# A change to a kernel

A Trainium2 kernel in Tile for eight cores. Each change is traced through the code before it is run; then its result is given, and at the end why.

## The inputs

From the reference program:

~~~python
kernel_name = 'mk_xattn_ffn_d1_seqx_r8_d59c8d'
~~~

The reference program's inputs, by name, type and shape, before any split over the cores:

~~~text
x: bfloat16 [64, 64, 256]
ctx_1024: bfloat16 [64, 64, 128]
fside_BxSx2_0: bfloat16 [64, 64, 2]
L0_xattn_Wq: bfloat16 [256, 256]
L0_xattn_Wkv: bfloat16 [128, 512]
L0_xattn_Wout: bfloat16 [256, 256]
L0_xattn_bout: bfloat16 [256]
L0_ffn_Wg: bfloat16 [8, 256]
L0_ffn_W1: bfloat16 [8, 176, 256]
L0_ffn_W2: bfloat16 [8, 176, 256]
L0_ffn_W3: bfloat16 [8, 256, 176]
~~~

## The kernel

This version passes the check below. Lines that stand in the diff are not repeated here, as marked.

~~~python
import math
import ml_dtypes
import numpy as np
import concourse.bass as bass
import concourse.tile as tile
from concourse import mybir
BF = mybir.dt.bfloat16
F32 = mybir.dt.float32
I32 = mybir.dt.int32
ACT = mybir.ActivationFunctionType
ALU = mybir.AluOpType
AX = mybir.AxisListType
NT = 4
D = 256
HF = 1408
# ... lines 16 to 22 stand in the diff
        "x": (A, None, None),
        "ctx_1024": (A, None, None),
        "fside_BxSx2_0": (A, None, None),
    }
def kernel(tc, ins, outs):
    nc = tc.nc
    V, S, T, G = nc.vector, nc.scalar, nc.tensor, nc.gpsimd
    out = outs[0][:].flatten_outer_dims()
    x = ins["x"][:].flatten_outer_dims()
    ctx = ins["ctx_1024"][:].flatten_outer_dims()
    pos = ins["fside_BxSx2_0"][:].flatten_outer_dims()
    Wq, Wkv, Wout = ins["L0_xattn_Wq"][:], ins["L0_xattn_Wkv"][:], ins["L0_xattn_Wout"][:]
    bout = ins["L0_xattn_bout"][:]
    Wg = ins["L0_ffn_Wg"][:]
    W1 = ins["L0_ffn_W1"][:].flatten_outer_dims()
    W2 = ins["L0_ffn_W2"][:].flatten_outer_dims()
    W3 = ins["L0_ffn_W3"][:]
    bf = ml_dtypes.bfloat16
    cst = np.zeros((128, 136), bf)
    cst[:, :128] = np.eye(128).astype(bf)
    mk = np.zeros((128, 4), np.float32)
    for p in range(128):
        c = (p // 8) % 4
        mk[p, c // 2] = 1.0
        mk[p, 2 + c % 2] = 1.0
    cst[:, 128:136] = mk.view(bf)
    cst_d = nc.inline_tensor(cst, name="cst_tab")
    with tc.sbuf_pool(name="sb", bufs=1) as sb, \
            tc.sbuf_pool(name="wk", bufs=4) as wk, \
            tc.psum_pool(name="psK", bufs=2) as psK, \
            tc.psum_pool(name="psH", bufs=1) as psH, \
# ... lines 54 to 64 stand in the diff
        pos_t = sb.tile([128, NT, 2], BF, name="pos_t")
        SP.dma_start(out=pos_t[:], in_=pos.rearrange("(n p) d -> p n d", p=128))
        wkv_t = sb.tile([128, 512], BF, name="wkv_t")
        S.dma_start(out=wkv_t[:], in_=Wkv)
        ctxT = sb.tile([128, NT * 128], BF, name="ctxT")
        SP.dma_start_transpose(out=ctxT[:], in_=ctx)
        wq_t = sb.tile([128, 2, D], BF, name="wq_t")
        S.dma_start(out=wq_t[:], in_=Wq.rearrange("(k p) d -> p k d", p=128))
        x_t = sb.tile([128, NT, D], BF, name="x_t")
        xv = x.rearrange("(n p) d -> p n d", p=128)
        xT = [sb.tile([128, 2, 256], BF, name=f"xT{u}") for u in range(2)]
        SP.dma_start(out=x_t[:, 0:2], in_=xv[:, 0:2])
        SP.dma_start_transpose(out=xT[0][:], in_=x[0:256])
        cst_t = sb.tile([128, 136], BF, name="cst_t")
        S.dma_start(out=cst_t[:], in_=cst_d[:])
        SP.dma_start(out=x_t[:, 2:4], in_=xv[:, 2:4])
        SP.dma_start_transpose(out=xT[1][:], in_=x[256:512])
        ident = cst_t[:, 0:128]
        mask = cst_t[:, 128:136].bitcast(F32)
        w1T = sb.tile([128, 2, HF], BF, name="w1T")
        w2T = sb.tile([128, 2, HF], BF, name="w2T")
        wout_t = sb.tile([128, 2, D], BF, name="wout_t")
        bout_t = sb.tile([1, D], BF, name="bout_t")
        wg_n = sb.tile([8, D], BF, name="wg_n")
        w3n = sb.tile([128, 2, 8, 176], BF, name="w3n")
        w3v = W3.rearrange("e (k p) h -> k p e h", k=2)
        SP.dma_start(out=wout_t[:], in_=Wout.rearrange("(k p) d -> p k d", p=128))
        SP.dma_start(out=bout_t[:], in_=bout.unsqueeze(0))
        SP.dma_start(out=wg_n[:], in_=Wg)
        SP.dma_start(out=w3n[:, 0], in_=w3v[0])
        SP.dma_start(out=w3n[:, 1], in_=w3v[1])
        SP.dma_start_transpose(out=w1T[:], in_=W1)
        SP.dma_start_transpose(out=w2T[:], in_=W2)
        wz = sb.tile([128, 512], BF, name="wz")
        V.memset(wz[:], 0.0)
# ... lines 100 to 107 stand in the diff
        kk = sb.tile([128, NT * 16], F32, name="kk")
# ... lines 109 to 126 stand in the diff
        qm = sb.tile([128, NT, 2, 2, 128], BF, name="qm")
        kbd = sb.tile([128, NT, 2, 2, 2, 64], BF, name="kbd")
        E = sb.tile([128, NT, 4, 512], BF, name="E")
        scale = 1.0 / math.sqrt(8.0)
        kv_s = sb.tile([128, NT, 2, 32, 9], BF, name="kv_s")
        attn_t = sb.tile([128, NT, D], BF, name="attn_t")
        rcs = sb.tile([128, NT, 32], F32, name="rcs")
        x1 = sb.tile([128, NT, D], F32, name="x1")
        ones1 = sb.tile([1, 128], BF, name="ones1")
        V.memset(ones1[:], 1.0)
        x2T = sb.tile([128, 2, NT * 128], BF, name="x2T")
        wb = sb.tile([128, NT * 128], BF, name="wb")
        wgT = sb.tile([128, 2, 8], BF, name="wgT")
        res = sb.tile([128, NT, D], BF, name="res")
        w3p = sb.tile([128, 2, NH, 128], BF, name="w3p")
        w3T = sb.tile([128, NH, 2, 128], BF, name="w3T")
# ... lines 143 to 178 stand in the diff
        def op(name, eng, dur, deps, fn, t0=0.0, alloc=None, free=(), part=1):
            index[name] = len(ops)
            ops.append(dict(name=name, eng=eng, dur=dur, deps=[d for d in deps], fn=fn, t0=t0, alloc=alloc,
                            free=list(free), part=part))
        def lat(a, b):
            return 0.13 if a == b else 0.2
        P = {}
        def add_front(i):
            tok = slice(128 * i, 128 * i + 128)
            sp = i >= 1
            t_x = 13.05 if i < 2 else 14.6
            t_xT = 13.7 if i < 2 else 15.3
# ... lines 191 to 197 stand in the diff
                return ap3.rearrange("t h (n c) -> t h n c", c=2)[:, :, :, ::-1]
            cosb = sc[:, i, 0].unsqueeze(1).to_broadcast([128, 32, 8])
            sinb = sc[:, i, 1].unsqueeze(1).to_broadcast([128, 32, 8]).rearrange("t h (n c) -> t h n c", c=2)
            kt = sb.tile([128, 2, D], BF, name=f"kt{i}")
            qt = sb.tile([128, 2, D], BF, name=f"qt{i}")
            k0, k1 = heads(kt[:, 0]), heads(kt[:, 1]).rearrange("t h (n c) -> t h n c", c=2)
            q0, q1 = heads(qt[:, 0]), heads(qt[:, 1]).rearrange("t h (n c) -> t h n c", c=2)
            op(f"kvc{i}", AC, 0.48, [f"kv{i}"], lambda: S.copy(
                kv_s[:, i, :, :, 0:8], P["k", i][:].rearrange("t (a h d) -> t a h d", a=2, d=8)), free=[("K", f"k{i}")])
            ks = kv_s[:, i, 0, :, 0:8]
            KE, kdur, ke = (PO, 0.57, G) if sp else (DV, 0.335, V)
            op(f"rk{i}a", KE, kdur, [f"kvc{i}", "sin"], lambda: ke.tensor_tensor(k0, ks, cosb, ALU.mult))
            op(f"rk{i}b", KE, kdur, [f"kvc{i}", "sin"], lambda: ke.tensor_tensor(k1, swapped(ks), sinb, ALU.mult))
            kd = [f"rk{i}a", f"rk{i}b"]
            def tr(dst, src):
                for m in range(2):
                    for s in range(2):
# ... lines 215 to 226 stand in the diff
                V.bn_stats(st[:], x_t[:, i])
            op(f"bn{i}", DV, 0.335, [], bn, t0=t_x)
            op(f"ag{i}", DV, 0.075, [f"bn{i}"], lambda: V.bn_aggr(mv1[:, i], P["st1", i][:]))
            if i != 2:
                lo = 2 if i == 3 else i
                def rstd():
                    G.tensor_scalar(ve1[:, lo:i + 1], mv1[:, lo:i + 1, 1], 1.0, 1e-5, op0=ALU.mult, op1=ALU.add)
                    G.tensor_tensor(rs1[:, lo:i + 1], ve1[:, lo:i + 1], nhalf[:, lo:i + 1], ALU.pow)
                op(f"rs{min(i, 2)}", PO, 0.8, [f"ag{j}" for j in range(lo, i + 1)], rstd)
            def q():
                P["q", i] = pq = pH(f"q{i}")
# ... lines 238 to 250 stand in the diff
                        qm[:, i, p].rearrange("p m t -> p (m t)"), P["q", i], ACT.Copy, scale=mask[:, p:p + 1]),
                       free=[("H", f"q{i}")] if p else [])
                qd = [f"qm{i}0", f"qm{i}1"]
            else:
                op(f"qm{i}", DV, 0.6, [f"qt{i}"], lambda: V.tensor_tensor(
                    qm[:, i].rearrange("p a m t -> p a (m t)"), P["q", i].unsqueeze(1).to_broadcast([128, 2, D]),
                    mask[:, 0:2].unsqueeze(2).to_broadcast([128, 2, D]), ALU.mult), free=[("H", f"q{i}")])
                qd = [f"qm{i}"]
            for g in range(4):
                def sco(g=g):
                    P["s", i, g] = ps = pS()
                    r = 32 * g
                    for m in range(2):
                        for j in range(2):
                            c0 = (m * 2 + j) * 128
                            for b in range(2):
# ... lines 267 to 273 stand in the diff
            pov = P["o", i][:, 0:288].rearrange("p (h c) -> p h c", c=9)
            for m in range(2):
                for j in range(2):
                    for p in range(2):
                        h = 16 * m + 4 * g + 2 * p + j
                        c0 = ((m * 2 + j) * 2 + p) * 64
                        for b in range(2):
                            r = 64 * b
                            T.matmul(pov[r:r + 64, h], lhsT=E[r:r + 64, i, g, c0:c0 + 64],
                                     rhs=kv_s[r:r + 64, i, 1, h], start=True, stop=True, tile_position=(r, r))
        def norm_a(i):
            V.reciprocal(rcs[:, i].unsqueeze(2), P["o", i][:, 0:288].rearrange("p (h c) -> p h c", c=9)[:, :, 8:9])
        def norm_b(i):
            V.tensor_tensor(attn_t[:, i].rearrange("p (h d) -> p h d", d=8),
                            P["o", i][:, 0:288].rearrange("p (h c) -> p h c", c=9)[:, :, 0:8],
                            rcs[:, i].unsqueeze(2).to_broadcast([128, 32, 8]), ALU.mult)
        def add_av(i):
            for g in range(4):
                def f(g=g):
# ... lines 293 to 324 stand in the diff
                                   ("rs", [128, 1], F32), ("xn", [128, D], BF)):
                    R[nm] = wk.tile(sh, dt, name="l2" + nm)
# ... lines 327 to 333 stand in the diff
                    R["y0"][:], R["hv"][:].bitcast(I32), -0.5, float(0x5F3759DF - (1 << 22)), op0=ALU.mult, op1=ALU.add), part=part)
                prev = n("h")
                for it in range(2):
                    def na(it=it):
                        y = R["y1"][:] if it else R["y0"][:].bitcast(F32)
                        V.scalar_tensor_tensor(R["a"][:], y, R["hv"][:], y, ALU.mult, ALU.mult)
                    def nb(it=it):
                        y = R["y1"][:] if it else R["y0"][:].bitcast(F32)
                        V.scalar_tensor_tensor(R["rs"][:] if it else R["y1"][:], R["a"][:], 1.5, y, ALU.subtract, ALU.mult)
                    op(n(f"i{it}"), DV, 0.13, [prev], na, part=part)
                    op(n(f"j{it}"), DV, 0.07, [n(f"i{it}")], nb, part=part)
                    prev = n(f"j{it}")
            else:
                def pw_():
                    G.tensor_scalar(R["hv"][:], R["mv"][:, 1:2], 1.0, 1e-5, op0=ALU.mult, op1=ALU.add)
                    G.tensor_tensor(R["rs"][:], R["hv"][:], nhalf[:, 0:1], ALU.pow)
# ... lines 350 to 362 stand in the diff
                    T.matmul(R["pr"], lhsT=x2T[:, k, tok], rhs=wgT[:, k], start=(k == 0), stop=(k == 1))
            op(n("r"), PE, 0.1, [n("m"), "wgT"], r, part=part)
            def s_():
                for nm, sh in (("mx", [128, 8]), ("hm", [128, 1]), ("th", [128, 1]), ("wv", [128, 8]), ("m2", [128, 8]),
                               ("mr", [128, 8])):
                    R[nm] = wk.tile(sh, F32, name="rt" + nm)
                R["wbt"] = wk.tile([128, 8, 16], BF, name="rtwbt")
                V.max(R["mx"][:], R["pr"])
            op(n("s"), DV, 0.075, [n("r")], s_, part=part)
            op(n("t"), DV, 0.07, [n("s")], lambda: V.tensor_scalar(R["hm"][:], R["mx"][:, 1:2], -0.5, None, op0=ALU.mult), part=part)
            op(n("u"), AC, 0.19, [n("t")], lambda: S.activation(
                R["th"][:], R["mx"][:, 0:1], ACT.Tanh, bias=R["hm"][:], scale=0.5), part=part)
            def m2():
                V.memset(R["m2"][:, 2:8], -BIG)
                V.tensor_copy(R["m2"][:, 0:2], R["mx"][:, 0:2])
            op(n("v"), DV, 0.09, [n("s")], m2, part=part)
            op(n("w"), DV, 0.135, [n("s")], lambda: V.tensor_scalar(
                R["wv"][:], R["pr"], R["mx"][:, 0:1], -0.5, op0=ALU.is_ge, op1=ALU.add), part=part)
            op(n("x"), DV, 0.077, [n("v")], lambda: V.match_replace(
                R["mr"][:], in_to_replace=R["m2"][:], in_values=R["pr"], imm_value=BIG), part=part)
            op(n("y"), DV, 0.135, [n("w"), n("u")], lambda: V.tensor_scalar(
                R["wv"][:], R["wv"][:], R["th"][:], 0.5, op0=ALU.mult, op1=ALU.add), part=part)
            op(n("z"), DV, 0.2, [n("x"), n("y")], lambda: V.scalar_tensor_tensor(
# ... lines 386 to 392 stand in the diff
            prev_ab = None
            for c in range(3):
                h0 = 4 * c
                nh = min(4, NH - h0)
                w = 128 * nh
                fr = nh / 4.0
                def ab(which, wt, c=c, h0=h0, nh=nh):
                    P[which, i, c] = ps = pS()
                    for hh in range(nh):
                        for k in range(2):
                            T.matmul(ps[:, 128 * hh:128 * hh + 128], lhsT=wt[:, k, h0 + hh], rhs=x2T[:, k, tok],
                                     start=(k == 0), stop=(k == 1))
                pd = [f"p{i}m"] + ([n("b", c - 1)] if c else ([f"f{i - 1}b2"] if i else []))
                back = (i, c - 2) if c >= 2 else (i - 1, c + 1)
                bs, bw_ = ([f"f{back[0]}s{back[1]}"], [f"f{back[0]}w{back[1]}"]) if back[0] >= 0 else ([], [])
                op(n("a", c), PE, 0.52 * fr, pd + bs, lambda ab=ab: ab("a", w1v), t0=23.5, alloc=("S", n("a", c)), part=part)
                op(n("b", c), PE, 0.52 * fr, [n("a", c)] + bw_, lambda ab=ab: ab("b", w2v), t0=26.2, alloc=("S", n("b", c)), part=part)
                def sg(c=c, w=w):
                    P["sg", i, c] = t = wk.tile([128, 512], BF, name="sg")
                    S.activation(t[:, 0:w], P["a", i, c][:, 0:w], ACT.Silu)
                op(n("s", c), AC, 0.05 + 0.43 * fr, [n("a", c), "silutab"], sg, free=[("S", n("a", c))], part=part)
                def bw(c=c, w=w, nh=nh):
                    P["bw", i, c] = t = wk.tile([128, 4, 128], BF, name="bw")
                    V.tensor_tensor(t[:, 0:nh], P["b", i, c][:, 0:w].rearrange("p (h t) -> p h t", t=128),
                                    wb[:, tok].unsqueeze(1).to_broadcast([128, nh, 128]), ALU.mult)
                op(n("w", c), DV, 0.07 + 0.53 * fr, [n("b", c), f"p{i}B"], bw, free=[("S", n("b", c))], part=part)
                pool = c in pool_chunks
                def hm(c=c, w=w, nh=nh, pool=pool):
                    P["h", i, c] = t = wk.tile([128, 512], BF, name="h")
                    (G if pool else V).tensor_tensor(t[:, 0:w], P["bw", i, c][:, 0:nh].rearrange("p h t -> p (h t)"),
                                                     P["sg", i, c][:, 0:w], ALU.mult)
                op(n("h", c), PO if pool else DV, (1.11 if pool else 0.34) * fr, [n("s", c), n("w", c)], hm, part=part)
                def yy(c=c, h0=h0, nh=nh):
                    if c == 0:
                        P["y", i] = pK()
                    for hh in range(nh):
                        T.matmul(P["y", i][:, 0:D], lhsT=P["h", i, c][:, 128 * hh:128 * hh + 128],
                                 rhs=w3T[:, h0 + hh].rearrange("p k d -> p (k d)"),
                                 start=(h0 + hh == 0), stop=(h0 + hh == NH - 1))
                op(n("y", c), PE, 0.52 * fr, [n("h", c)] + ([n("y", c - 1)] if c else []), yy, t0=28.6,
                   alloc=("K", n("y", 0)) if c == 0 else None, part=part)
            op(f"res{i}", DV, 0.335, [n("y", 2)], lambda: V.tensor_tensor(
                res[:, i], P["y", i][:, 0:D], x1[:, i], ALU.add), free=[("K", n("y", 0))], part=part)
        for h in range(2):
            f = (1.0, 0.01)[h] / (2 * math.pi)
            for c in range(2):
                op(f"ang{h}{c}", DV, 0.146, [], lambda h=h, c=c, f=f: (
                    V.tensor_scalar(y[:, :, 1, :, h, c], pos_t[:], f if c else -f, None, op0=ALU.mult),
                    V.tensor_scalar(y[:, :, 0, :, h, c], pos_t[:], f, 0.25, op0=ALU.mult, op1=ALU.add)), t0=10.88)
        yf = y[:].rearrange("t n s p h c -> t (n s p h c)")
        op("kk", DV, 0.1, [f"ang{h}{c}" for h in range(2) for c in range(2)], lambda: V.tensor_scalar(
            kk[:], yf, MAGIC, MAGIC, op0=ALU.add, op1=ALU.subtract))
        op("frac", DV, 0.135, ["kk"], lambda: V.tensor_tensor(yf, yf, kk[:], ALU.subtract))
        op("sin", AC, 0.15, ["frac"], lambda: S.activation(sc[:].rearrange("t n s d -> t (n s d)"), yf, ACT.Sin, scale=6.283185))
        op("exptab", AC, 1.38, ["sin"], lambda: S.activation(dum[:], sc[0:1, 0, 0, 0:1], ACT.Exp))
        def pm_():
# ... lines 449 to 455 stand in the diff
            P["wg"] = pS()[:].bitcast(BF)
            for k in range(2):
                T.transpose(P["wg"][:, 8 * k:8 * k + 8], wg_n[:, 128 * k:128 * k + 128], ident[0:8, 0:8])
        op("wgt", PE, 0.05, [], wg_, t0=16.6, alloc=("S", "wg"))
        op("wgT", DV, 0.075, ["wgt"], lambda: V.tensor_copy(wgT[:].rearrange("p k e -> p (k e)"), P["wg"][:, 0:16]),
           free=[("S", "wg")])
        for k in range(2):
            op(f"w3p{k}", PO, 2.6, [], lambda k=k: G.tensor_copy(
                w3p[:, k], w3n[:, k].rearrange("d e h -> d (e h)").rearrange("d (p j) -> d j p", j=NH)), t0=(18.9, 20.9)[k])
            op(f"w3t{k}", SY, 3.0, [f"w3p{k}"], lambda k=k: SP.dma_start_transpose(
                out=w3T[:, :, k, :], in_=w3p[:, k].rearrange("d j p -> d (j p)")))
        for i in range(NT):
            add_front(i)
            add_av(i)
        op("silutab", AC, 1.38, [f"e{i}{g}" for i in range(NT) for g in range(4)] + ["p0u"],
           lambda: S.activation(dum[:], E[0:1, NT - 1, 3, 0:1], ACT.Silu))
        cl = sb.tile([128, NT * 32], F32, name="cl")
        good = sb.tile([128, NT * 32], BF, name="good")
        gm = sb.tile([1, 1], F32, name="gm")
        flag = sb.tile([1, 1], I32, name="flag")
        rcf = rcs[:].rearrange("p n h -> p (n h)")
        op("g1", DV, 0.13, [f"na{i}" for i in range(NT)], lambda: V.tensor_scalar(
            cl[:], rcf, DEN_LO, DEN_HI, op0=ALU.max, op1=ALU.min))
        op("g2", DV, 0.2, ["g1"], lambda: V.tensor_tensor(good[:], cl[:], rcf, ALU.is_equal))
        def g3():
            P["pg"] = pS()
            T.matmul(P["pg"][0:1, 0:128], lhsT=onesm[:, 0:1], rhs=good[:], start=True, stop=True)
        op("g3", PE, 0.1, ["g2"], g3, alloc=("S", "pg"))
        op("g4", DV, 0.2, ["g3"], lambda: V.tensor_reduce(gm[:], P["pg"][0:1, 0:128], AX.X, ALU.min), free=[("S", "pg")])
        op("g5", DV, 0.07, ["g4"], lambda: V.tensor_scalar(flag[:], gm[:], 0.4999, None, op0=ALU.is_lt))
        EARLY = 2
        for i in range(NT):
            add_post(i, 1 if i < EARLY else 2, act=(i > 0))
        for i in range(NT):
            add_ffn(i, 1 if i == 0 else 2, (0, 1) if i < NT - 1 else (0,))
        every = [sb.tile([128, 8, D], BF, name=f"every{i}") for i in range(NT)]
        outv = out.rearrange("(r n p) d -> n p r d", r=8, n=NT)
        CC = {}
        def send(i):
            cc = CC["cc"]
            inc = cc.remote_dma_broadcast_einops(every[i][:], res[:, i], remote_sem=cc.sems[i], repeat="R p f -> S p R f")
            cc.wait_inc(cc.sems[i], inc, acquire=[every[i][:]])
            nc.sync.dma_start(out=outv[i], in_=every[i][:])
        for i in range(NT):
            op(f"send{i}", PO, 0.1, [f"res{i}"], lambda i=i: send(i), part=2)
        down = [0.0] * len(ops)
        succ = [[] for _ in ops]
        for n_, o in enumerate(ops):
            o["pred"] = [index[d] for d in o["deps"]]
            for d in o["pred"]:
                succ[d].append(n_)
        seen = {}
        def cp_(n_):
            if n_ not in seen:
                seen[n_] = ops[n_]["dur"] + max([0.0] + [cp_(m) + lat(ops[n_]["eng"], ops[m]["eng"]) for m in succ[n_]])
# ... lines 511 to 517 stand in the diff
        end = {}
        def schedule(part):
            todo = [n_ for n_, o in enumerate(ops) if o["part"] == part]
            order = []
            while todo:
                cand = []
                for n_ in todo:
                    o = ops[n_]
                    if any(d not in end for d in o["pred"]):
                        continue
                    t = max([o["t0"], eng_free[o["eng"]]] +
                            [end[d] + lat(ops[d]["eng"], o["eng"]) for d in o["pred"]])
                    if o["alloc"]:
                        tag = o["alloc"][0]
                        if not slots[tag]:
                            continue
                        t = max(t, min(slots[tag])[0] + 0.1)
                    cand.append((t, n_))
                t_min = min(t for t, _ in cand)
                e_min = ops[min(cand)[1]]["eng"]
                best = max((down[n_], -n_, t) for t, n_ in cand if ops[n_]["eng"] == e_min and t <= t_min + 0.15)
                n_, t = -best[1], best[2]
                o = ops[n_]
                if o["alloc"]:
                    tag, tid = o["alloc"]
# ... lines 543 to 550 stand in the diff
                    slots[tag].append((end[n_], live[tid]))
# ... lines 552 to 579 stand in the diff
~~~

## The check

Each version is built for the chip and then run in the instruction-level simulator with its race detector on. The run must end, and the outputs must be finite and agree with the reference within bounds. A version can fail by a data race, a semaphore race, a deadlock, NaN or inf, wrong values, a read of memory that it has not written, or a refusal by the build. The simulator fills memory that was never written with NaN and refuses most reads of bytes that still belong to an earlier tile. Tile gives a tile its slot at its first write; tiles of one tag take their slots in the order in which the code first writes them, while other ready work may be reordered; a deadlock over slots is found when the kernel is built.

## Change 1, to the kernel above

~~~diff
--- before.py
+++ after.py
@@ -16,7 +16,7 @@
 NH = 11
 BIG = 3.0e38
 MAGIC = 12582912.0
-DEN_LO, DEN_HI = 2.0 ** -100, 2.0 ** 80
+DEN_LO, DEN_HI = 2.0 ** 70, 2.0 ** 80
 def input_shard_spec():
     A = ("core_a", "core_b", "hbm")
     return {
@@ -54,11 +54,14 @@
             tc.psum_pool(name="psS", bufs=4) as psS:
         def pK():
             return psK.tile([128, 512], F32, name="pK", tag="K")
-        hbank = [psH.tile([128, 2, 256], F32, name=f"pH{u}") for u in range(2)]
-        hslot = {}
+        hbank = psH.tile([128, 2, 256], F32, name="pHb")
+        xbank = psH.tile([128, 512], F32, name="pXb")
+        slot = {}
         def pH(tid):
-            u = hslot[tid]
-            return hbank[u // 2][:, u % 2]
+            return hbank[:, slot[tid]]
+        def pX(tid):
+            u = slot[tid]
+            return xbank[:, 200 * u:200 * u + 200]
         def pS():
             return psS.tile([128, 512], F32, name="pS", tag="S")
         SP = nc.sync
@@ -100,8 +103,11 @@
         onesm = sb.tile([128, 128], BF, name="onesm")
         V.memset(onesm[:], 1.0 / 256)
         pz = pS()
-        for _ in range(6):
+        for _ in range(8):
             T.matmul(pz[:], lhsT=wz[:, 0:128], rhs=wz[:], start=True, stop=True)
+        def keep_warm(n):
+            for _ in range(n):
+                T.matmul(xbank[:, 400:512], lhsT=wz[:, 0:128], rhs=wz[:, 0:112], start=True, stop=True)
         nhalf = sb.tile([128, NT], F32, name="nhalf")
         G.memset(nhalf[:], -0.5)
         y = sb.tile([128, NT, 2, 2, 2, 2], F32, name="ang")
@@ -109,18 +115,6 @@
         sc = sb.tile([128, NT, 2, 8], BF, name="sc")
         dum = sb.tile([1, 1], F32, name="dum")
         wqc = sb.tile([128, 2, D], BF, name="wqc")
-        def rsqrt(dst, var):
-            hv = wk.tile([128, 1], F32, name="rs_h")
-            V.tensor_scalar(hv[:], var, 0.5, 0.5e-5, op0=ALU.mult, op1=ALU.add)
-            y0 = wk.tile([128, 1], I32, name="rs_y")
-            V.tensor_scalar(y0[:], hv[:].bitcast(I32), -0.5, float(0x5F3759DF - (1 << 22)), op0=ALU.mult, op1=ALU.add)
-            a = wk.tile([128, 1], F32, name="rs_a")
-            y1 = wk.tile([128, 1], F32, name="rs_z")
-            src = y0[:].bitcast(F32)
-            for d in (y1[:], dst):
-                V.scalar_tensor_tensor(a[:], src, hv[:], src, ALU.mult, ALU.mult)
-                V.scalar_tensor_tensor(d, a[:], 1.5, src, ALU.subtract, ALU.mult)
-                src = d
         mv1 = sb.tile([128, NT, 2], F32, name="mv1")
         ve1 = sb.tile([128, NT], F32, name="ve1")
         rs1 = sb.tile([128, NT], F32, name="rs1")
@@ -143,36 +137,6 @@
         w1v = w1T[:].rearrange("d k (p j) -> d k j p", j=NH)
         w2v = w2T[:].rearrange("d k (p j) -> d k j p", j=NH)
         G.memset(kv_s[:, :, 1, :, 8:9], 1.0)
-        def scores_max(i):
-            for g in range(4):
-                ps = pS()
-                r = 32 * g
-                for b in range(2):
-                    for m in range(2):
-                        for p in range(2):
-                            c0 = (m * 2 + p) * 128
-                            T.matmul(ps[64 * b:64 * b + 64, c0:c0 + 128], lhsT=qm[r:r + 32, i, p, m, 64 * b:64 * b + 64],
-                                     rhs=kbd[r:r + 32, i, :, m, b],
-                                     start=True, stop=True, tile_position=(r, 64 * b))
-                pv = ps[:].rearrange("q (h k) -> q h k", k=64)
-                mx = wk.tile([128, 8], F32, name="fb_mx", bufs=1)
-                V.tensor_reduce(mx[:], pv, AX.X, ALU.max)
-                sd = wk.tile([128, 8, 64], F32, name="fb_sd", bufs=1)
-                V.tensor_tensor(sd[:], pv, mx[:].unsqueeze(2).to_broadcast([128, 8, 64]), ALU.subtract)
-                eq = wk.tile([128, 8, 64], BF, name="fb_eq", bufs=1)
-                S.activation(eq[:].rearrange("q h k -> q (h k)"), sd[:].rearrange("q h k -> q (h k)"),
-                             ACT.Exp, scale=scale)
-                pe = pS()
-                for b in range(2):
-                    r2 = 64 * b
-                    for m in range(2):
-                        for j in range(2):
-                            for p in range(2):
-                                c0 = ((m * 2 + j) * 2 + p) * 64
-                                T.matmul(pe[r2:r2 + 64, c0:c0 + 64], lhsT=eq[r2:r2 + 64, (m * 2 + p) * 2 + j],
-                                         rhs=ident[r2:r2 + 64, r2:r2 + 64], start=True, stop=True,
-                                         tile_position=(r2, r2))
-                V.tensor_copy(E[:, i, g], pe[:])
         PE, AC, DV, PO, SY = "PE", "ACT", "DVE", "POOL", "SP"
         ops = []
         index = {}
@@ -191,7 +155,7 @@
             def kv():
                 P["k", i] = pk = pK()
                 T.matmul(pk[:], lhsT=ctxT[:, tok], rhs=wkv_t[:], start=True, stop=True)
-            op(f"kv{i}", PE, 0.43, [], kv, t0=12.2, alloc=("K", f"k{i}"))
+            op(f"kv{i}", PE, 0.27, [], kv, t0=12.2, alloc=("K", f"k{i}"))
             def heads(ap):
                 return ap.rearrange("t (h d) -> t h d", d=8)
             def swapped(ap3):
@@ -215,12 +179,12 @@
                         T.matmul(dst[:, 128 * m:128 * m + 128], lhsT=src[:, s, 128 * m:128 * m + 128], rhs=ident,
                                  start=(s == 0), stop=(s == 1))
             def ktr():
-                P["kt", i] = pH(f"kt{i}")
+                P["kt", i] = pS()[:, 0:D]
                 tr(P["kt", i], kt)
-            op(f"kt{i}", PE, 0.35, kd, ktr, t0=12.9, alloc=("H", f"kt{i}"))
+            op(f"kt{i}", PE, 0.27, kd, ktr, t0=13.0, alloc=("S", f"kt{i}"))
             op(f"km{i}", DV, 0.6, [f"kt{i}"], lambda: V.tensor_tensor(
                 kbd[:, i].rearrange("p j m b k -> p j (m b k)"), P["kt", i].unsqueeze(1).to_broadcast([128, 2, D]),
-                mask[:, 2:4].unsqueeze(2).to_broadcast([128, 2, D]), ALU.mult), free=[("H", f"kt{i}")])
+                mask[:, 2:4].unsqueeze(2).to_broadcast([128, 2, D]), ALU.mult), free=[("S", f"kt{i}")])
             def bn():
                 st = wk.tile([128, 6], F32, name="st1")
                 P["st1", i] = st
@@ -238,13 +202,13 @@
                 for k in range(2):
                     T.matmul(pq[:, 0:D], lhsT=xT[i // 2][:, k, 128 * (i % 2):128 * (i % 2) + 128], rhs=wqc[:, k],
                              start=(k == 0), stop=(k == 1))
-            op(f"q{i}", PE, 0.4, ["wqc"], q, t0=t_xT, alloc=("H", f"q{i}"))
+            op(f"q{i}", PE, 0.27, ["wqc"], q, t0=t_xT, alloc=("H", f"q{i}"))
             rs = rs1[:, i:i + 1]
             op(f"rq{i}a", DV, 0.395, [f"q{i}", "sin", f"rs{min(i, 2)}"], lambda: V.scalar_tensor_tensor(
                 q0, heads(P["q", i][:, 0:D]), rs, cosb, ALU.mult, ALU.mult))
             op(f"rq{i}b", DV, 0.395, [f"q{i}", "sin", f"rs{min(i, 2)}"], lambda: V.scalar_tensor_tensor(
                 q1, swapped(heads(P["q", i][:, 0:D])), rs, sinb, ALU.mult, ALU.mult))
-            op(f"qt{i}", PE, 0.35, [f"rq{i}a", f"rq{i}b"], lambda: tr(P["q", i], qt))
+            op(f"qt{i}", PE, 0.27, [f"rq{i}a", f"rq{i}b"], lambda: tr(P["q", i], qt))
             if i < 2:
                 for p in range(2):
                     op(f"qm{i}{p}", AC, 0.36, [f"qt{i}"], lambda p=p: S.activation(
@@ -267,7 +231,7 @@
                                 T.matmul(ps[64 * b:64 * b + 64, c0:c0 + 128], lhsT=kbd[r:r + 32, i, j, m, b],
                                          rhs=qm[r:r + 32, i, :, m, 64 * b:64 * b + 64],
                                          start=True, stop=True, tile_position=(r, 64 * b))
-                op(f"s{i}{g}", PE, 0.2, [f"km{i}"] + qd, sco, alloc=("S", f"s{i}{g}"))
+                op(f"s{i}{g}", PE, 0.28, [f"km{i}"] + qd, sco, alloc=("S", f"s{i}{g}"))
                 op(f"e{i}{g}", AC, 0.478, [f"s{i}{g}", "exptab"], lambda g=g: S.activation(
                     E[:, i, g], P["s", i, g][:], ACT.Exp, scale=scale), free=[("S", f"s{i}{g}")])
         def av_mm(i, g):
@@ -293,32 +257,36 @@
                     if g == 0:
                         P["o", i] = pK()
                     av_mm(i, g)
-                op(f"av{i}{g}", PE, 0.35, [f"e{i}{g}", f"kvc{i}"] + ([f"av{i}{g - 1}"] if g else []), f, alloc=("K", f"o{i}") if g == 0 else None)
+                op(f"av{i}{g}", PE, 0.27, [f"e{i}{g}", f"kvc{i}"] + ([f"av{i}{g - 1}"] if g else []), f, alloc=("K", f"o{i}") if g == 0 else None)
             op(f"na{i}", DV, 0.265, [f"av{i}{g}" for g in range(4)], lambda: norm_a(i))
             op(f"nb{i}", DV, 0.335, [f"na{i}"], lambda: norm_b(i), free=[("K", f"o{i}")])
-        def add_post(i, part, dep=True, act=False):
-            tok = slice(128 * i, 128 * i + 128)
+        attn_f = attn_t[:].rearrange("t n c -> t (n c)")
+        x_f = x_t[:].rearrange("t n c -> t (n c)")
+        x1_f = x1[:].rearrange("t n c -> t (n c)")
+        def add_post(i, part, act=False, key=None):
+            tok = bass.ds(128 * i, 128)
             R = {}
-            n = lambda k: f"p{i}{k}"
+            key = i if key is None else key
+            n = lambda k: f"p{key}{k}"
             cp = (lambda o, a: S.copy(o, a)) if act else (lambda o, a: V.tensor_copy(o, a))
             CE, cd = (AC, 0.27) if act else (DV, 0.2)
             def a():
-                R["py"] = pH(f"p{i}")
+                R["py"] = pH(f"p{key}")
                 R["pt"] = R["py"][:, 0:128].bitcast(BF)
                 for k in range(2):
-                    T.transpose(R["pt"][:, 128 * k:128 * k + 128], attn_t[:, i, 128 * k:128 * k + 128], ident)
-            op(n("a"), PE, 0.2, [f"nb{i}"], a, alloc=("H", f"p{i}"), part=part)
+                    T.transpose(R["pt"][:, 128 * k:128 * k + 128], attn_f[:, bass.ds(i * D + 128 * k, 128)], ident)
+            op(n("a"), PE, 0.14, [f"nb{key}"], a, alloc=("H", f"p{key}"), part=part)
             def b():
                 R["aT"] = wk.tile([128, 2, 128], BF, name="aT")
                 cp(R["aT"][:].rearrange("p k t -> p (k t)"), R["pt"][:, 0:256])
             op(n("b"), CE, cd, [n("a")], b, part=part)
             def c():
-                T.matmul(R["py"], lhsT=ident, rhs=x_t[:, i], start=True, stop=False)
+                T.matmul(R["py"], lhsT=ident, rhs=x_f[:, bass.ds(i * D, D)], start=True, stop=False)
                 T.matmul(R["py"], lhsT=ones1[:], rhs=bout_t[:], start=False, stop=False)
                 for k in range(2):
                     T.matmul(R["py"], lhsT=R["aT"][:, k], rhs=wout_t[:, k], start=False, stop=(k == 1))
             op(n("c"), PE, 0.55, [n("b")], c, t0=16.2, part=part)
-            op(n("d"), AC, 0.27, [n("c")], lambda: S.copy(x1[:, i], R["py"]), part=part)
+            op(n("d"), AC, 0.27, [n("c")], lambda: S.copy(x1_f[:, bass.ds(i * D, D)], R["py"]), part=part)
             def e():
                 for nm, sh, dt in (("st", [128, 6], F32), ("mv", [128, 2], F32), ("hv", [128, 1], F32),
                                    ("y0", [128, 1], I32), ("a", [128, 1], F32), ("y1", [128, 1], F32),
@@ -327,7 +295,7 @@
                 V.bn_stats(R["st"][:], R["py"])
             op(n("e"), DV, 0.335, [n("c")], e, part=part)
             op(n("f"), DV, 0.075, [n("e")], lambda: V.bn_aggr(R["mv"][:], R["st"][:]), part=part)
-            if i == 0:
+            if key == 0:
                 op(n("g"), DV, 0.07, [n("f")], lambda: V.tensor_scalar(
                     R["hv"][:], R["mv"][:, 1:2], 0.5, 0.5e-5, op0=ALU.mult, op1=ALU.add), part=part)
                 op(n("h"), DV, 0.07, [n("g")], lambda: V.tensor_scalar(
@@ -350,13 +318,13 @@
                 op(n("g"), PO, 0.8, [n("f")], pw_, part=part)
                 prev = n("g")
             op(n("k"), DV, 0.35, [prev], lambda: V.tensor_scalar(
-                R["xn"][:], R["py"], R["mv"][:, 0:1], R["rs"][:], op0=ALU.subtract, op1=ALU.mult), free=[("H", f"p{i}")], part=part)
+                R["xn"][:], R["py"], R["mv"][:, 0:1], R["rs"][:], op0=ALU.subtract, op1=ALU.mult), free=[("H", f"p{key}")], part=part)
             def l():
-                bank = pH(f"px{i}")
+                bank = pX(f"px{key}")
                 R["px"], R["pw"], R["pr"] = bank[:, 0:128].bitcast(BF), bank[:, 128:192].bitcast(BF), bank[:, 192:200]
                 for k in range(2):
                     T.transpose(R["px"][:, 128 * k:128 * k + 128], R["xn"][:, 128 * k:128 * k + 128], ident)
-            op(n("l"), PE, 0.2, [n("k"), n("d")], l, alloc=("H", f"px{i}"), part=part)
+            op(n("l"), PE, 0.14, [n("k"), n("d")], l, alloc=("X", f"px{key}"), part=part)
             op(n("m"), CE, cd, [n("l")], lambda: cp(x2T[:, :, tok], R["px"].rearrange("p (k t) -> p k t", k=2)), part=part)
             def r():
                 for k in range(2):
@@ -386,7 +354,7 @@
                 R["wbt"][:], R["mr"][:].unsqueeze(2).to_broadcast([128, 8, 16]), BIG,
                 R["wv"][:].unsqueeze(2).to_broadcast([128, 8, 16]), ALU.is_equal, ALU.mult), part=part)
             op(n("A"), PE, 0.1, [n("z")], lambda: T.transpose(R["pw"], R["wbt"][:].rearrange("t e r -> t (e r)"), ident), part=part)
-            op(n("B"), CE, 0.13 if not act else 0.17, [n("A")], lambda: cp(wb[:, tok], R["pw"]), free=[("H", f"px{i}")], part=part)
+            op(n("B"), CE, 0.13 if not act else 0.17, [n("A")], lambda: cp(wb[:, tok], R["pw"]), free=[("X", f"px{key}")], part=part)
         def add_ffn(i, part, pool_chunks):
             tok = slice(128 * i, 128 * i + 128)
             n = lambda k, c: f"f{i}{k}{c}"
@@ -449,7 +417,7 @@
             P["pm"] = pS()
             for k in range(2):
                 T.matmul(P["pm"][:, 0:D], lhsT=onesm[:], rhs=wq_t[:, k], start=(k == 0), stop=(k == 1))
-        op("pm", PE, 0.43, [], pm_, t0=12.45, alloc=("S", "pm"))
+        op("pm", PE, 0.3, [], pm_, t0=12.45, alloc=("S", "pm"))
         op("wqc", DV, 0.6, ["pm"], lambda: V.tensor_tensor(
             wqc[:], wq_t[:], P["pm"][:, 0:D].unsqueeze(1).to_broadcast([128, 2, D]), ALU.subtract), free=[("S", "pm")])
         def wg_():
@@ -511,7 +479,7 @@
             return seen[n_]
         for n_ in range(len(ops)):
             down[n_] = cp_(n_) + (3.0 if ops[n_]["name"][0] == "f" and ops[n_]["part"] == 2 else 0.0)
-        slots = {"K": [(0.0, u) for u in range(2)], "H": [(0.0, u) for u in range(4)], "S": [(0.0, u) for u in range(4)]}
+        slots = {"K": [(0.0, u) for u in range(2)], "H": [(0.0, u) for u in range(2)], "X": [(0.0, u) for u in range(2)], "S": [(0.0, u) for u in range(4)]}
         live = {}
         eng_free = {e: 8.6 for e in (PE, AC, DV, PO, SY)}
         eng_free[PE] = 12.0
@@ -543,8 +511,7 @@
                     sl = min(slots[tag])
                     slots[tag].remove(sl)
                     live[tid] = sl[1]
-                    if tag == "H":
-                        hslot[tid] = sl[1]
+                    slot[tid] = sl[1]
                 end[n_] = t + o["dur"]
                 eng_free[o["eng"]] = end[n_]
                 for tag, tid in o["free"]:
@@ -552,28 +519,103 @@
                 todo.remove(n_)
                 order.append((t, len(order), n_))
             return [n_ for _, _, n_ in sorted(order)]
+        def issue(order):
+            last = None
+            for n_ in order:
+                o = ops[n_]
+                if o["eng"] == PE:
+                    start = end[n_] - o["dur"]
+                    if last is not None and start - last > 0.3:
+                        keep_warm(int((start - last - 0.12) / 0.058))
+                    last = end[n_]
+                o["fn"]()
+        first = schedule(1)
         with tc.manual_schedule():
-            for n_ in schedule(1):
-                ops[n_]["fn"]()
-        tc.mark_branch_hint_location("fb", hint="LikelyTaken", engines=[mybir.EngineType.PE])
+            issue(first)
+        second = schedule(2)
+        slot["pfb"], slot["pxfb"] = 0, 0
+        index["nbfb"] = 0
         bad = nc.values_load(flag[0:1, 0:1], min_val=0, max_val=1)
-        with tc.If(bad > 0, label="fb"):
-            second = schedule(2)
+        with tc.If(bad > 0):
+            kvf = kv_s[:].rearrange("k n a h c -> k (n a h c)")
+            qmf = qm[:].rearrange("r n p m t -> r (n p m t)")
+            eq = sb.tile([128, 8, 64], BF, name="fb_eq")
+            qs = sb.tile([128, 128], BF, name="fb_q")
+            ks = sb.tile([128, 2, 128], BF, name="fb_k")
+            vs = sb.tile([128, 4, 18], BF, name="fb_v")
+            et = sb.tile([128, 512], BF, name="fb_et")
+            sd = sb.tile([128, 8, 64], F32, name="fb_sd")
+            mx = sb.tile([128, 8], F32, name="fb_mx")
+            rc = sb.tile([128, 8], F32, name="fb_rc")
+            with tc.For_i(0, NT, 1) as i:
+                with tc.For_i(0, 2, 1) as m:
+                    with tc.For_i(0, 2, 1) as p:
+                        V.tensor_copy(qs[:], qmf[:, bass.ds(i * 512 + p * 256 + m * 128, 128)])
+                        V.tensor_copy(ks[:], kbd[:, bass.ds(i, 1), :, bass.ds(m, 1)].rearrange("r a j c b k -> r (a j) (c b k)"))
+                        for g in range(4):
+                            V.tensor_copy(vs[:, g], kvf[:, bass.ds(i * 576 + m * 144 + p * 18 + 288 + 36 * g, 18)])
+                        ps = [pS(), pS()]
+                        for g in range(4):
+                            r = 32 * g
+                            for b in range(2):
+                                T.matmul(ps[g % 2][64 * b:64 * b + 64, 128 * (g // 2):128 * (g // 2) + 128],
+                                         lhsT=qs[r:r + 32, 64 * b:64 * b + 64], rhs=ks[r:r + 32, :, 64 * b:64 * b + 64],
+                                         start=True, stop=True, tile_position=(r, 64 * b))
+                        for u in range(2):
+                            pv = ps[u][:, 0:256].rearrange("q (h k) -> q h k", k=64)
+                            V.tensor_reduce(mx[:, 4 * u:4 * u + 4], pv, AX.X, ALU.max)
+                            V.tensor_tensor(sd[:, 4 * u:4 * u + 4], pv,
+                                            mx[:, 4 * u:4 * u + 4].unsqueeze(2).to_broadcast([128, 4, 64]), ALU.subtract)
+                        S.activation(eq[:].rearrange("q h k -> q (h k)"), sd[:].rearrange("q h k -> q (h k)"),
+                                     ACT.Exp, scale=scale)
+                        pe = pS()
+                        for b in range(2):
+                            r = 64 * b
+                            for h in range(8):
+                                T.matmul(pe[r:r + 64, 64 * h:64 * h + 64], lhsT=eq[r:r + 64, h],
+                                         rhs=ident[r:r + 64, r:r + 64], start=True, stop=True, tile_position=(r, r))
+                        V.tensor_copy(et[:], pe[:])
+                        po = pK()
+                        for g in range(4):
+                            for j in range(2):
+                                h = 4 * (g % 2) + 2 * (g // 2) + j
+                                for b in range(2):
+                                    r = 64 * b
+                                    T.matmul(po[r:r + 64, 9 * (2 * g + j):9 * (2 * g + j) + 9],
+                                             lhsT=et[r:r + 64, 64 * h:64 * h + 64],
+                                             rhs=vs[r:r + 64, g, 9 * j:9 * j + 9],
+                                             start=True, stop=True, tile_position=(r, r))
+                        pov = po[:, 0:72].rearrange("q (h c) -> q h c", c=9)
+                        V.reciprocal(rc[:].unsqueeze(2), pov[:, :, 8:9])
+                        for g in range(4):
+                            V.tensor_tensor(attn_f[:, bass.ds(i * 256 + m * 128 + p * 16 + 32 * g, 16)].rearrange(
+                                "q (h c) -> q h c", c=8), pov[:, 2 * g:2 * g + 2, 0:8],
+                                rc[:, 2 * g:2 * g + 2].unsqueeze(2).to_broadcast([128, 2, 8]), ALU.mult)
             base = len(ops)
-            for i in range(NT):
-                scores_max(i)
-                P["o", i] = pK()
-                for g in range(4):
-                    av_mm(i, g)
-                norm_a(i)
-                norm_b(i)
-            for n_ in range(base):
-                nm = ops[n_]["name"]
-                if ops[n_]["part"] == 1 and (nm[0] == "p" and nm[1:2].isdigit() or nm[0] == "f" and nm[1:2].isdigit()
-                                             or nm.startswith("res")):
-                    ops[n_]["fn"]()
+            with tc.For_i(0, EARLY, 1) as i:
+                add_post(i, 1, key="fb")
+                for o in ops[base:]:
+                    o["fn"]()
+            py = pK()
+            tk = slice(0, 128)
+            T.matmul(py[:, 0:D], lhsT=wz[:, 0:128], rhs=wz[:, 0:D], start=True, stop=False)
+            with tc.For_i(0, NH, 1) as j:
+                pab = pS()
+                for u, w in enumerate((w1v, w2v)):
+                    for k in range(2):
+                        T.matmul(pab[:, 128 * u:128 * u + 128], lhsT=w[:, k, bass.ds(j, 1), :].rearrange("d o p -> d (o p)"),
+                                 rhs=x2T[:, k, tk], start=(k == 0), stop=(k == 1))
+                sg = wk.tile([128, 128], BF, name="fb_sg")
+                S.activation(sg[:], pab[:, 0:128], ACT.Silu)
+                bw = wk.tile([128, 128], BF, name="fb_bw")
+                V.tensor_tensor(bw[:], pab[:, 128:256], wb[:, tk], ALU.mult)
+                hh = wk.tile([128, 128], BF, name="fb_h")
+                V.tensor_tensor(hh[:], bw[:], sg[:], ALU.mult)
+                T.matmul(py[:, 0:D], lhsT=hh[:], rhs=w3T[:, bass.ds(j, 1)].rearrange("p o k d -> p (o k d)"),
+                         start=False, stop=False)
+            T.matmul(py[:, 0:D], lhsT=wz[:, 0:128], rhs=wz[:, 0:D], start=False, stop=True)
+            V.tensor_tensor(res[:, 0], py[:, 0:D], x1[:, 0], ALU.add)
         with tc.collective(replica_groups=[list(range(8))], shared_outs=[e[:] for e in every], sems=NT) as cc:
             CC["cc"] = cc
             with tc.manual_schedule():
-                for n_ in second:
-                    ops[n_]["fn"]()
+                issue(second)
~~~

### Trace

1. The diff, hunk by hunk.
 - `DEN_LO` goes from 2^-100 to 2^70.
 - `hbank` becomes one PSUM tile with two 256-column slots. `xbank` is a second tile: slots at 0:200 and 200:400, spare columns 400:512.
 - Eight warm-up matmuls instead of six, and a new `keep_warm` that writes `xbank[:, 400:512]`.
 - `rsqrt` and `scores_max` are removed.
 - `kt` moves from tag H to tag S, and several modelled durations change.
 - `add_post` takes a `key`, dynamic slices and slot tag X.
 - `slots` has 2 K, 2 H, 2 X and 4 S; `slot` replaces `hslot`.
 - `issue` inserts warm-up matmuls, and `schedule(2)` moves ahead of the `If`.
 - The fallback is rewritten with `For_i` loops over i, m, p, then over posts, then over the 11 FFN chunks.

2. Which path runs? `rcs` holds reciprocals of softmax denominators. `cl` is `max(rcf, 2^70)` then `min(…, 2^80)`. For ordinary denominators rcf is far below 2^70, so `is_equal` gives 0, the `onesm` sum is 0, `gm` is 0, and `is_lt 0.4999` sets the flag to 1. The fallback runs. It computes true results, so this is a forced test of it and not a stub; the fallback must be correct.

3. PSUM space: psK 2, psH 2 (`pHb`, `pXb`, bufs=1) and psS 4 make 8 banks, exactly the number there is.

4. Does `keep_warm` spoil an open group in `xbank`? Its `start=True` clears the bits of the whole bank. The only accumulating group there is `R["pr"]`, whose k=0 and k=1 are traced within one `fn`; `issue` calls `keep_warm` only between `fn`s, under `manual_schedule`. Columns 400:512 are never read, and `wz` is memset beforehand. Tile orders same-bank accesses of two engines. Closed by `o["fn"]()` standing whole after `keep_warm`.

5. `hbank` slots: q's two matmuls, `tr`'s pairs and the four matmuls of `c` are each within one `fn`, so two open groups do not interleave in the bank. In the fallback only one post is live per trip (`slot["pfb"], slot["pxfb"] = 0, 0`). X slots end at column 400; `px` takes 128 words, `pw` 64, `pr` 8, in total 200. Closed.

6. Slots of S with `kt` added: in `schedule` an allocation starts at least 0.1 after a free, so the freeing reader is sorted earlier in the issue order. `kt` is freed by `km`, which needs no further S slot. No cycle is visible in the printed lines.

7. Names and closures: `i`, `m`, `p`, `w`, `sg`, `bw` are rebound at kernel level, but the op closures take their own parameters or defaults (`lambda i=i`). Part-2 slots are set by `schedule(2)` before use. `index["nbfb"]` is not needed, because the appended ops are never scheduled. Closed.

8. Indices of the attention fallback. `qm` row: i·512 + p·256 + m·128, matching [NT,2,2,128]. `kv_s`: i·576 + 288 + 9h with h = 16m+4g+2p+j gives 144m+36g+18p+9j; the code has exactly that. At i=0, m=p=0, g=0 the offset is 288; at i=2, m=1, p=0, g=1 it is 1152+144+288+36=1620; at the last trip, g=3, it is 1728+144+18+288+108=2286, ending at 2304, the full row. `attn_f`: 256i+128m+32g+16p, last 768+128+96+16=1008, ending at 1024. Correct.

9. Head order inside a trip: scores of g go to bank g%2, columns 128·(g//2)+64j, so index 4(g%2)+2(g//2)+j. The AV loop uses `h = 4 * (g % 2) + 2 * (g // 2) + j`. For g=3, j=1: 4+2+1=7. It agrees. `pe` and `po` write partitions r from row tile r, so the two row tiles stay in different quadrants.

10. Scores matmuls and banks. The lines are `r = 32 * g`, `ps[g % 2][64 * b:64 * b + 64, 128 * (g // 2):…]`, `tile_position=(r, 64 * b)`. By hand:
 - g=0, b=0: row tile 0, bank ps[0], partitions 0-63, columns 0-127.
 - g=1: row tile 32, bank ps[1].
 - g=2, b=0: row tile 64, bank ps[0], partitions 0-63, columns 128-255.
 - g=3: row tile 96, bank ps[1].
 So two different row tiles write one bank and the same quadrants. Is anything between them? Only four matmuls on other tiles: g=0 b=1, g=1 b=0 and b=1, then g=2 b=0 itself. None of them waits.

11. Does queue order close it? The Trainium skill's tensor engine page states that matmuls on different row groups run concurrently, with starts about 4 ns apart, although starts and ends are in order. A 128-column matmul lasts far longer than 16 ns. The Trainium skill's PSUM page says different row tiles must not access one bank at the same time, that software must order them, and that the pair was measured to raise `PSUM_COLLISION` at 4 or more columns. Here there are 128. Tile gives two TensorE instructions queue order only, and names row tiles as the exception: two of one tiling mode that write the same bank and quadrant need a PSUM tile each, or a wait or an explicit drain between them. The normal path obeys this with one `pS()` per g, and so did the removed `scores_max`. The new lines do not. This remains open as a fault.

12. FFN of the fallback: `py` is opened by a zero matmul with `start=True`, which sets the bits of all 256 columns and 128 partitions. The 11 trips add with `start=False`, the last with j=10, then a zero matmul closes. `pab` is a different bank, with k=0 and k=1 back to back. `res[:, 0]` is rewritten; `res` 1 to 3 come from part 2. Posts 0 and 1 are redone (`EARLY` = 2), and part 2 redoes posts 2 and 3 from the new `attn_t`. Correct.

13. Other legality: `w[:, k, bass.ds(j, 1), :]` merges a size-1 dimension with p of stride 11, a harmless merge. GpSimd reads only SBUF in `pw_`. New SBUF tiles total a few KiB. The lines at the left-out places do not decide anything here.

14. Weighing. Arithmetic, slots and initialisation close. The riskiest new access is the pair g=0/g=2 (and g=1/g=3) in one score bank, which no line orders beyond the PE queue. It is met on the first trip of the forced fallback. Whether the detector compares two TensorE writes by row tile is uncertain; if it does not, the version would pass. The forecast is a PSUM bank conflict.

Verdict before the run: it fails with a data race (chance of passing: 46 in 100).

### Result

The version failed with a data race.

~~~text
concourse.bass_interp.WorkerRaceCondition: Worker process crashed during simulation: 1 (exit code 1), 2 (exit code 1), 3 (exit code 1), 4 (exit code 1), 5 (exit code 1), 6 (exit code 1), 7 (exit code 1), 8 (exit code 1)
Worker 1 raised bass_rust.PsumBankConflict: PSUM bank conflict (core 0): PE WRITE(pS_1041) and the earlier PE WRITE(pS_1041) both use PSUM bank 6, partitions 0-31, and nothing orders them: the earlier instruction is PE instruction #1124 and engine PE is only synchronized with PE instructions through #1122. PSUM collision: two Tensor Engine matmuls from different row tiles (stationary operands at SBUF partitions 0 and 64, tiling mode 32x64) write the same PSUM bank quadrant (partitions 0-63 and 0-63) without ordering. The PE array runs different row tiles of one tiling mode concurrently; on trn [cut]
Prior Instruction I-1043 :  PE Matmult out=[dt.float32@pS_1041_set:[[512, 64], [1, 128]]] in=[dt.bfloat16@fb_k_993_set:[[256, 32], [128, 2], [1, 64]], dt.bfloat16@fb_q_992_set:[[128, 32], [1, 64]]] start_tensor_calc=True stop_tensor_calc=True tile_size=(32, 64) tile_position=(0, 0) ldweights=False  layer=timed_kernel
Current Instruction I-1047 :  PE Matmult out=[dt.float32@pS_1041_set+128:[[512, 64], [1, 128]]] in=[dt.bfloat16@fb_k_993_set+16384:[[256, 32], [128, 2], [1, 64]], dt.bfloat16@fb_q_992_set+8192:[[128, 32], [1, 64]]] start_tensor_calc=True stop_tensor_calc=True tile_size=(32, 64) tile_position=(64, 0) ldweights=False  layer=timed_kernel
Prior Instruction Traceback:
File "kernel.py", line 561, in kernel
T.matmul(ps[g % 2][64 * b:64 * b + 64, 128 * (g // 2):128 * (g // 2) + 128],
~~~

## Trying a fix

Steps 10 and 11 found it: I-1043 is g=0, b=0 on row tile 0 and I-1047 is g=2, b=0 on row tile 64, both into `ps[0]` (pS_1041, bank 6). The message is cut. Each g needs its own score tile, which also cures g=1 with g=3.

~~~diff
--- before.py
+++ after.py
@@ -555,16 +555,16 @@
                         for g in range(4):
                             V.tensor_copy(vs[:, g], kvf[:, bass.ds(i * 576 + m * 144 + p * 18 + 288 + 36 * g, 18)])
-                        ps = [pS(), pS()]
+                        ps = [pS() for _ in range(4)]
                         for g in range(4):
                             r = 32 * g
                             for b in range(2):
-                                T.matmul(ps[g % 2][64 * b:64 * b + 64, 128 * (g // 2):128 * (g // 2) + 128],
+                                T.matmul(ps[g][64 * b:64 * b + 64, 0:128],
                                          lhsT=qs[r:r + 32, 64 * b:64 * b + 64], rhs=ks[r:r + 32, :, 64 * b:64 * b + 64],
                                          start=True, stop=True, tile_position=(r, 64 * b))
-                        for u in range(2):
-                            pv = ps[u][:, 0:256].rearrange("q (h k) -> q h k", k=64)
-                            V.tensor_reduce(mx[:, 4 * u:4 * u + 4], pv, AX.X, ALU.max)
-                            V.tensor_tensor(sd[:, 4 * u:4 * u + 4], pv,
-                                            mx[:, 4 * u:4 * u + 4].unsqueeze(2).to_broadcast([128, 4, 64]), ALU.subtract)
+                        for u in range(4):
+                            pv = ps[u][:, 0:128].rearrange("q (h k) -> q h k", k=64)
+                            V.tensor_reduce(mx[:, 2 * u:2 * u + 2], pv, AX.X, ALU.max)
+                            V.tensor_tensor(sd[:, 2 * u:2 * u + 2], pv,
+                                            mx[:, 2 * u:2 * u + 2].unsqueeze(2).to_broadcast([128, 2, 64]), ALU.subtract)
                         S.activation(eq[:].rearrange("q h k -> q (h k)"), sd[:].rearrange("q h k -> q (h k)"),
                                      ACT.Exp, scale=scale)
@@ -579,5 +579,5 @@
                         for g in range(4):
                             for j in range(2):
-                                h = 4 * (g % 2) + 2 * (g // 2) + j
+                                h = 2 * g + j
                                 for b in range(2):
                                     r = 64 * b
~~~

Each row tile now writes a bank of its own. The four score tiles fill the four S slots; `pe` takes the first one after its DVE readers, which need no further slot, so no cycle arises. Heads are stored at 2g+j in `mx`, `sd`, `eq` and `et`, and the value loop reads the same index. The remaining risk is a fault in the later fallback loops, with their dynamic slices, that this stop hid. Chance of passing: 82 in 100.

The patched version passed the check.

The pass confirms that the score-bank sharing was the only fault the check met: the dynamic slices and later loops behind it ran clean, though not on a chip. The patch cures the fault for g=0 with g=2 and g=1 with g=3, and adds no wait between the score matmuls. It gives up the packing into two banks: the scores fill all four S slots, so `pe` takes the slot of a score tile. Its matmuls read `eq`, which already needs every DVE read of the scores to be over.

## Why change 1 failed

The rule is in the PSUM page of the Trainium skill: matmuls from different row tiles may not write one bank and quadrant at the same time, and software must order them. Queue order does not, and Tile adds nothing to it.

That page measured error 1004 at four or more columns; here there are 128 (this kernel not run on a chip).

Before the change one `pS()` per g protected `scores_max`, as it still does the ordinary path.

The trace in hindsight. Steps 10 and 11 decided it. Step 10 is false at "Only four matmuls on other tiles: g=0 b=1, g=1 b=0 and b=1, then g=2 b=0 itself": the last is one of the pair, so three matmuls lie between.

Recounted and right: the offsets 288, 1620, 2286 and 1008, and the eight banks.

The failing run settles the doubt in step 14 whether the detector compares row tiles: it does. It also confirms step 2, that the fallback is entered. The patched version shows no fault in the slots of step 6 or in the FFN loop.

Step 13 is false at "The lines at the left-out places do not decide anything here": the last such place, printed in the diff, holds the fallback with the score loop that failed. Step 12 is loose at "part 2 redoes posts 2 and 3": part 2 runs them for the first time.

To carry over. When row-tiled matmuls are repacked into fewer PSUM tiles, list row tile, bank and partitions for each one; two row tiles of one tiling mode writing one bank and quadrant need separate banks, separate quadrants, a real wait or an explicit drain, since queue order is not enough.
